# A change to a kernel

A Trainium2 kernel in raw Bass. Each change is traced through the code before it is run; then its result is given, and at the end why.

## The inputs

From the reference program:

~~~python
kernel_name = 'mk_gnn_resnorm_d2_gnn_r8_96c75d'
~~~

The reference program's inputs, by name, type and shape:

~~~text
x: float32 [12500, 64]
src: int32 [412500]
dst: int32 [412500]
edge_attr_2: float32 [412500, 2]
edge_attr_64: float32 [412500, 64]
L1_gnn_flux_Wh: float32 [3, 64, 64]
L1_gnn_flux_bh: float32 [3, 64]
L1_gnn_flux_Wo: float32 [64, 128]
L1_gnn_flux_bo: float32 [128]
L1_gnn_flux_ln_w: float32 [128]
L1_gnn_flux_ln_b: float32 [128]
L1_gnn_a_Wh: float32 [3, 64, 64]
L1_gnn_a_bh: float32 [3, 64]
L1_gnn_a_Wo: float32 [64, 64]
L1_gnn_a_bo: float32 [64]
L1_gnn_a_ln_w: float32 [64]
L1_gnn_a_ln_b: float32 [64]
~~~

## The kernel

This version passes the check below. Parts that the changes do not touch are left out, as marked.

~~~python
from contextlib import ExitStack, contextmanager
import concourse.bass as bass
import concourse.mybir as mybir
F32 = mybir.dt.float32
BF16 = mybir.dt.bfloat16
I32 = mybir.dt.int32
U8 = mybir.dt.uint8
FP8 = mybir.dt.float8e4
ALU = mybir.AluOpType
ACT = mybir.ActivationFunctionType
AX = mybir.AxisListType.X
P = 128
N = 12500
E = 412500
C = 64
K = 16
# ... lines 17 to 44 left out
JG = 14
# ... lines 46 to 50 left out
HE = 1024
TL = HE // P
HS = -(-E // HE)
SUB = HE // 2
SUBS = 2 * HS
# ... lines 56 to 60 left out
RB = 8
# ... lines 62 to 64 left out
DP = PAIRS - HQ
# ... lines 66 to 68 left out
PARTS = GC // GB
# ... lines 70 to 76 left out
DONE = (HS - RB - (HS - RB) % RB - DONE_LAG * RB) // RB
DONE_PEEL = RB + (HS - RB) % RB + DONE_LAG * RB
# ... lines 79 to 82 left out
class Chunk:
    def __init__(self, r, place, ring=NB):
        self.r, self.place, self.ring = r, place, ring
        self.c = r * ring + place
        self.b, self.b2 = place % ring, place % 2
        self.turn = r + place // ring
        self.turn2 = r * (ring // 2) + place // 2
        self.turn4 = r * (ring // 4) + place // 4
        self.fifth = r * (ring // 5) + place // 5
    def before(self):
        return Chunk(self.r, self.place - 1, self.ring)
    def back(self, k):
        return Chunk(self.r, self.place - k, self.ring)
def chunks(eng, body, total=CH, ring=NB, more=0):
    peel = ring + (total - ring) % ring + more * ring
    for c in range(peel):
        body(Chunk(0, c, ring))
    with eng.Fori(0, (total - peel) // ring) as r:
        for j in range(ring):
            body(Chunk(r, peel + j, ring))
# ... lines 103 to 122 left out
def build_program(nc, x, src, dst, nvec, fWh, fbh, fWo, fbo, flw, flb, aWh, abh, aWo, abo, alw, alb, out):
# ... lines 124 to 145 left out
    with top:
# ... lines 147 to 183 left out
        with nc.Else():
            nc.all_engine_barrier()
            with ExitStack() as ctx:
# ... lines 187 to 197 left out
                for layer, table in ((1, x), (2, X), (3, X)):
                    gcn_pass(nc, f"l{layer}", table, src_sb, keep, S, run_end)
                    node_sums(nc, f"n{layer}", S, X, run_end, carried, ident, goes_on, passes, ends_here,
# ... lines 201 to 370 left out
def find_nodes(nc, x, src, dst, nvec, XP, DST, SRC2, ET, NEAR16, BASE, BASE_F, src_f, node_ramp, rises, row_key, ident, ones,
               cnt, has, rcnt, end_idx, start_idx, beyond, src_at, near_at, slot_at, picked):
    with semaphores(nc) as sem_, ExitStack() as ctx:
# ... lines 374 to 391 left out
        base, base_i, after, gap = sb("base", [RR, 8]), sb("base_i", [RR, 8], I32), sb("after", [RR, 2], I32), sb("gap", [RR, 8])
# ... lines 393 to 420 left out
        def _(pool):
# ... lines 422 to 424 left out
            pool.iota(done_by[:, :], pattern=[[RB * HE, DONE]], base=(DONE_PEEL - RB) * HE, channel_multiplier=0,
# ... lines 426 to 692 left out
def gather_rows(pool, XP, src_at, rows, used, fetched, before, ahead=None):
# ... lines 694 to 704 left out
def first_layer(nc, SRC2, A, XP, XP2, parts, rcnt, cnt, ident, src_at, near_at, slot_at, picked, values):
    now, new = parts
    with semaphores(nc) as sem_, ExitStack() as ctx:
# ... lines 708 to 751 left out
        def _(sp):
# ... lines 753 to 768 left out
            for c in range(DP - 2, DP):
                store(Chunk(0, c, 2))
            sp.wait_ge(edge_made, HQ)
            sp.dma_start(XP2[:, 0:HQ * 6 * C], new[:, 0:2 * HQ, :].rearrange("p j c -> p (j c)")).then_inc(tabled, 16)
            for c in range(DP - 3, DP):
                table(Chunk(0, c, 2))
# ... lines 775 to 778 left out
        def _(dve):
# ... lines 780 to 788 left out
            def mean(o, sums, at):
                o.link(dve.tensor_reduce(xw[:, :, :], sums, AX, ALU.add))
# ... lines 791 to 832 left out
            trim(Chunk(0, 0, 2 * PARTS))
            chunks(dve, step, DP - 1, 2 * PARTS)
            step(Chunk(0, DP - 1, 2 * PARTS), False)
            for c in range(DP - 2, DP):
                finish(Chunk(0, c, 2 * PARTS))
        @block.tensor
        def _(pe):
# ... lines 840 to 844 left out
            def turn(h):
                pe.wait_ge(masked, h.c + 1)
                if not early(h, 1):
                    pe.wait_ge(slots_ready, h.c)
                for i in range(2):
                    mm = pe.matmul(turned_ps[:, i, :], picked[:, h.place % PICKS, :, :, i].rearrange("p j s -> p (j s)"),
                                   ident_bf[:, :], start=True, stop=True)
                mm.then_inc(turned, 1)
# ... lines 853 to 880 left out
            turn(Chunk(0, 0, 2 * PARTS))
            chunks(pe, step, DP - 1, 2 * PARTS)
            step(Chunk(0, DP - 1, 2 * PARTS), False)
            last = Chunk(0, DP - 1, 2 * PARTS)
# ... lines 885 to 887 left out
            for at in range(2 * J):
                dense(last, at // J, at % J)
        @block.scalar
        def _(act):
# ... lines 892 to 913 left out
            list_slots(Chunk(0, 0, 2))
            chunks(act, step, DP - 1, 2)
            step(Chunk(0, DP - 1, 2), False)
# ... lines 917 to 923 left out
def edge_sums(pe, b, sel, rows, edge_acc, sel_ready, fetched, edge_made, used, layer):
    m = b.place % PARTS
    pe.wait_ge(fetched[b.b2], 16 * 2 * GB * (layer * BLKS // 2 + b.turn2 + 1))
    pe.wait_ge(sel_ready, layer * BLKS + b.c + 1)
    if m == 0 and not early(b, 1):
        pe.wait_ge(edge_made, layer * HQ + b.fifth)
# ... lines 930 to 946 left out
        self.turn = h.r * ((2 * PARTS + 2) // RN) + place // RN
# ... lines 948 to 953 left out
def later_layers(nc, A, XP2, XP3, parts, rcnt, src_at, near_at, values, x, T5, Y3, eps_col, ident,
                 fWh, fbh, fWo, fbo, flw, flb, aWh):
    with semaphores(nc) as sem_, ExitStack() as ctx:
# ... lines 957 to 986 left out
        names = "squares rooted normed turned x_ready h_ready m_ready y_ready y_done o_ready o_used sq_ready var2 std_ready row_done y3_done x_copied"
# ... lines 988 to 997 left out
        def _(act):
# ... lines 999 to 1022 left out
            def node(it):
                act.wait_ge(sems["squares"], it.n + 1)
# ... lines 1025 to 1044 left out
        def _(sp):
            def load(h, layer):
                b = (h.b2 + layer) % 2
                if layer or not early(h, 2):
                    sp.wait_ge(summed, layer * DP + h.c - 1)
# ... lines 1050 to 1066 left out
            for c in range(DP - 4, DP):
                for it in items(Chunk(0, c, 2 * PARTS)):
# ... lines 1069 to 1072 left out
        def _(pe):
            def turn(it):
                pe.wait_ge(sems["normed"], it.n + 1)
                if from_item(it, 1):
                    pe.wait_ge(sems["x_ready"], it.n)
                pe.transpose(tp, xn[:, it.slot, :, :].rearrange("p j c -> p (j c)"), ident[:, :]).then_inc(sems["turned"], 1)
# ... lines 1079 to 1087 left out
            def last(it):
# ... lines 1089 to 1094 left out
            stages = (turn, first, lambda it: hidden(it, 1), lambda it: hidden(it, 2), last)
            def step(h, layer):
                b, now = (h.b2 + layer) % 2, parts[1 - layer]
                pe.wait_ge(brought[b], 16 * (layer * ((DP + 1 - b) // 2) + h.turn2 + 1))
                if not early(h, 2):
                    pe.wait_ge(made, layer * DP + h.c - 1)
                elif layer:
                    pe.wait_ge(made, layer * DP)
                    pe.wait_ge(edge_made, layer * HQ)
                pe.sem_inc(issued, 1)
                due = items(h.back(1)) if layer and not early(h, 1) else []
                for at in range(2 * J):
                    half, j = at // J, at % J
                    if at == J and not early(h, 1):
                        edge_sums(pe, h.back(1), sel, rows, edge_acc, sel_ready, fetched, edge_made, used, layer)
                    for it, begin in zip(due[::-1], (120, 20)):
                        if at >= begin and (at - begin) % 18 == 0 and (at - begin) // 18 < len(stages):
                            stages[(at - begin) // 18](it)
# ... lines 1113 to 1119 left out
            for it in items(Chunk(0, DP - 1, 2 * PARTS)):
                for run in stages:
                    run(it)
        @block.vector
        def _(dve):
# ... lines 1125 to 1133 left out
            def mean(o, sums, at, done):
                o.link(dve.tensor_reduce(xw[:, :, :], sums, AX, ALU.add))
# ... lines 1136 to 1150 left out
            for c in range(2):
                step(Chunk(0, c, 2 * PARTS))
# ... lines 1153 to 1168 left out
            for c in range(2, 2 * PARTS + 1):
                step(Chunk(0, c, 2 * PARTS))
            with dve.Fori(0, (DP - 1 - 2 * PARTS) // (2 * PARTS)) as r:
                for p in range(2 * PARTS):
                    step(Chunk(r, 2 * PARTS + 1 + p, 2 * PARTS))
# ... lines 1174 to 1205 left out
            def norm(it, sums, done):
# ... lines 1207 to 1210 left out
                oi.link(dve.tensor_reduce(xw[:, :, :], sums, AX, ALU.add))
# ... lines 1212 to 1214 left out
                def root():
                    dve.sem_inc(sems["squares"], 1)
# ... lines 1217 to 1219 left out
                layer_norm(oi, dve, own, square[:, :, :], stat[:, :], mean_col[:, :], eps_col, root, C)
# ... lines 1221 to 1239 left out
            nodes(Chunk(0, DP - 1, 2 * PARTS))
# ... lines 1241 to 1313 left out
                o.link(dve.tensor_copy(run_end[:, 0:C], carry[:, :]))
def mend(nc, sem_, ctx, tag, S, width, run_end, carried, ident, goes_on, passes, ends_here, lead_idx, mended):
    sem = lambda name: sem_(f"{tag}_m_{name}")
    sb = lambda name, shape, dt=F32: ctx.enter_context(nc.sbuf_tensor(f"{tag}_m_{name}", shape, dt))
    parts = [(lo, min(lo + P, width)) for lo in range(0, width, P)]
    n = len(parts)
    turned_ps = [ctx.enter_context(nc.psum_tensor(f"{tag}_m_turned{i}", [P, P], F32)) for i in range(n)]
    back_ps = [ctx.enter_context(nc.psum_tensor(f"{tag}_m_back{i}", [P, P], F32)) for i in range(n)]
    arriving = sb("arriving", [P, n, P])
    coming = sb("coming", [P, n, P])
    turned, swept, turned_back, order, set_ = (sem(s) for s in ("turned", "swept", "turned_back", "order", "set"))
    def pe_part(pe):
        for i, (lo, hi) in enumerate(parts):
            pe.transpose(turned_ps[i][0:hi - lo, :], run_end[:, lo:hi], ident[:, :]).then_inc(turned, 1)
        for i, (lo, hi) in enumerate(parts):
            w = hi - lo
            pe.wait_ge(swept, i + 1)
            pe.transpose(back_ps[i][:, 0:w], coming[0:w, i, :], ident[0:w, 0:w]).then_inc(turned_back, 1)
    def dve_part(dve):
        o = Chain(dve, order)
        for i, (lo, hi) in enumerate(parts):
            w = hi - lo
            dve.wait_ge(turned, i + 1)
            o.link(dve.memset(arriving[0:w, i, 0:1], 0.0))
            o.link(dve.tensor_tensor(arriving[0:w, i, 1:P], turned_ps[i][0:w, 0:P - 1], goes_on[0:w, 1:P], ALU.mult))
            o.link(dve.tensor_tensor_scan(coming[0:w, i, :], passes[0:w, :], arriving[0:w, i, :], 0.0, ALU.mult, ALU.add))
            dve.tensor_tensor(coming[0:w, i, :], coming[0:w, i, :], ends_here[0:w, :], ALU.mult).then_inc(swept, 1)
        for i, (lo, hi) in enumerate(parts):
            dve.wait_ge(turned_back, i + 1)
            dve.tensor_copy(carried[:, lo:hi], back_ps[i][:, 0:hi - lo]).then_inc(set_, 1)
    def pool_part(pool):
        pool.wait_ge(set_, n)
        pool.indirect_dma_start(S, bass.IndirectOffsetOnAxis(ap=lead_idx[:, 0:1], axis=0), carried[:, 0:width], None,
                                compute_op=ALU.add).then_inc(mended, 16)
        pool.wait_ge(mended, 16)
    return pe_part, dve_part, pool_part
def node_sums(nc, tag, S, X, run_end, carried, ident, goes_on, passes, ends_here, lead_idx, end_idx, rcnt):
    with semaphores(nc) as sem_, ExitStack() as ctx:
        sem = lambda name: sem_(f"{tag}_{name}")
        sb = lambda name, shape, dt=F32: ctx.enter_context(nc.sbuf_tensor(f"{tag}_{name}", shape, dt))
        sums = sb("sums", [P, J, C])
        mended, scaled, stored = sem("mended"), sem("scaled"), sem("stored")
        fetched = [sem(f"fetched{g}") for g in range(NG)]
        block = ctx.enter_context(nc.Block())
        pe_part, dve_part, pool_part = mend(nc, sem_, ctx, tag, S, C, run_end, carried, ident, goes_on,
                                            passes, ends_here, lead_idx, mended)
        @block.tensor
        def _(pe):
            pe_part(pe)
        @block.vector
        def _(dve):
            dve_part(dve)
            for g in range(NG):
                js = slice(g * JG, (g + 1) * JG)
                dve.wait_ge(fetched[g], 16 * JG)
                dve.tensor_tensor(sums[:, js, :], sums[:, js, :],
                                  rcnt[:, js].unsqueeze(2).broadcast_to([P, JG, C]), ALU.mult).then_inc(scaled, 1)
        @block.gpsimd
        def _(pool):
            pool_part(pool)
            for j in range(J):
                pool.indirect_dma_start(sums[:, j, :], None, S,
                                        bass.IndirectOffsetOnAxis(ap=end_idx[:, j:j + 1], axis=0))\
                    .then_inc(fetched[j // JG], 16)
        @block.sync
        def _(sp):
            for g in range(NG):
                sp.wait_ge(scaled, g + 1)
                sp.dma_start(X.rearrange("(j p) c -> p j c", p=P)[:, g * JG:(g + 1) * JG, :],
                             sums[:, g * JG:(g + 1) * JG, :]).then_inc(stored, 16)
            sp.wait_ge(stored, 16 * NG)
def layer_norm(o, dve, h, sq, stat, mean, eps_col, root, n):
    G = h.shape[1]
    wide = lambda col: col.unsqueeze(2).broadcast_to([P, G, n])
    o.link(dve.tensor_reduce(mean, h, AX, ALU.add))
    o.link(dve.tensor_scalar(mean, mean, 1.0 / n, None, ALU.mult))
    o.link(dve.tensor_tensor(h, h, wide(mean), ALU.subtract))
    o.link(dve.tensor_tensor(sq, h, h, ALU.mult))
    o.link(dve.tensor_reduce(stat, sq, AX, ALU.add))
    root()
# ... lines 1394 to 1400 stand in the diff
        sem = lambda name: sem_(f"edge_{name}")
        sb = lambda name, shape, dt=F32: ctx.enter_context(nc.sbuf_tensor(f"edge_{name}", shape, dt))
        ps = lambda name, shape: ctx.enter_context(nc.psum_tensor(f"edge_{name}", shape, F32))
        rows = sb("rows", [P, RB, TL, W5])
        et = sb("et", [P, RB, 4, TL])
        near = sb("near", [WK, 4, HE], BF16)
        yd = sb("yd", [WK, 4, 2, 3 * C], BF16)
        sel_t = sb("sel_t", [WK, 2, HE], BF16)
        sel = sb("sel", [P, RB, 3, TL, NW])
        sel_r = sb("sel_r", [P, 2, TL, NW])
        yc = sb("yc", [P, 2, TL, C])
        hT = [sb(f"h{i}", [P, 2, 4 * P]) for i in range(3)]
        z, zx = sb("z", [P, 2, TL, W6]), sb("zx", [P, 2, TL, W6])
        sq = sb("sq", [P, TL, C])
        ssq = sb("ssq", [P, 2, TL])
        seg = sb("seg", [P, RB, W6])
        base_i = sb("base_i", [1, SUBS + 2], I32)
        base_f = sb("base_f", [P, SUBS + 2])
        gap = sb("gap", [P, SUBS])
        edge_of = sb("edge_of", [P, SUBS, 4])
        edge_now = sb("edge_now", [P, 2, 2, 4])
        in_quad = sb("in_quad", [P, 4])
        ramp = sb("ramp", [P, NW])
        thirds, part_id = sb("thirds", [P, NW]), sb("part_id", [P, 1])
        node_of = sb("node_of", [P, 1])
        W = sb("W", [P, 2, P])
        WO = sb("WO", [P, P])
        wo = sb("wo", [P, C])
        wmean = sb("wmean", [P, 1])
        bo = sb("bo", [P, C])
        bo_rest = sb("bo_rest", [P, C])
        bo_parts = sb("bo_parts", [P, 3, C], BF16)
        bo3 = sb("bo3", [P, TL, C], BF16)
        ones = sb("ones", [P, P], BF16)
        bh = sb("bh", [P, 3])
        node_sums, own = sb("node_sums", [P, 2, 4, W6]), sb("own", [P, 2, W5])
        res, mix, done_sq = sb("res", [P, 2, C]), sb("mix", [P, 2, C]), sb("done_sq", [P, 2, C])
        done_stat, done_mean, eps4_col = sb("done_stat", [P, 2]), sb("done_mean", [P, 2]), sb("eps4_col", [P, 1])
        alw_b, alb_b = sb("alw", [P, C]), sb("alb", [P, C])
        tp, zp = ps("tp", [P, 4 * P]), ps("zp", [P, TL, C])
        mp = [ps(f"mp{i}", [P, 4 * P]) for i in range(2)]
        seg_ps = [ps(f"seg{u}", [P, 512]) for u in range(2)]
        names = ("cleared loaded setup order_a order_b ramps issued y_made tp_made sel_made h0_made h1_made h2_made m1_made m2_made "
                 "zp_made z_made zp_used sq_made ssq_made std_made scaled seg_made seg_out stored padded storing base_in "
                 "done_in done_used done_squares done_rooted done_made done_out order_c")
        sems = {k: sem(k) for k in names.split()}
        ring = lambda name, n: [sem(f"{name}{b}") for b in range(n)]
        et_in, gathered = ring("et_in", RB), ring("gathered", RB)
        near_in, yd_in = ring("near_in", 4), ring("yd_in", 4)
        n_loaded = 16 * (2 * (2 + 3 + 1) + 4)
        block = ctx.enter_context(nc.Block())
        @block.sync
        def _(sp):
            L = sems["loaded"]
            sp.dma_start(base_i[:, :], BASE.rearrange("(o s) -> o s", o=1)[:, 0:SUBS + 2]).then_inc(sems["base_in"], 16)
            for c in range(AHEAD):
                sp.dma_start(et[:, c, :, :].rearrange("p f t -> p (f t)"),
                             ET[:, c % 4, c // 4 * 4 * TL:(c // 4 + 1) * 4 * TL]).then_inc(et_in[c], 16)
            sp.wait_ge(sems["cleared"], 3)
            for half in range(2):
                r = slice(C * half, C * half + C)
                for i in range(2):
                    sp.dma_start(W[r, i, r], aWh[i + 1, :, :]).then_inc(L, 16)
                for i in range(3):
                    sp.dma_start(bh[r, i:i + 1], abh[i, :].rearrange("(c o) -> c o", o=1)).then_inc(L, 16)
                sp.dma_start(wo[r, :], aWo).then_inc(L, 16)
            sp.dma_start(alw_b[:, :], alw.partition_broadcast(P)).then_inc(L, 16)
            sp.dma_start(alb_b[:, :], alb.partition_broadcast(P)).then_inc(L, 16)
            sp.dma_start(bo[:, :], abo.partition_broadcast(P)).then_inc(L, 16)
            sp.dma_start(base_f[:, :], BASE_F[0:SUBS + 2].partition_broadcast(P)).then_inc(L, 16)
            sp.wait_ge(sems["base_in"], 16)
            def base_of(s):
                return sp.value_load(base_i[0:1, bass.ds(s, 1)], min_val=0, max_val=N - 1)
            def store(h, u):
                sp.wait_ge(sems["seg_out"], 2 * h.c + u + 1)
                sp.sem_inc(sems["storing"], 1)
                if u == 0 and early(h, 1):
                    sp.wait_ge(sems["padded"], 16)
                else:
                    sp.wait_ge(sems["stored"], (2 * h.c + u) * 16)
                sp.sem_inc(sems["storing"], 1)
                sp.dma_start(ACC[bass.ds(base_of(2 * h.c + u), NW), :, :].rearrange("n k c -> k n c"),
                             seg[:, h.b % 4 * 2 + u, :]).then_inc(sems["stored"], 16)
            def step(h):
                if not early(h, BACK):
                    store(h.back(BACK), 0)
# ... lines 1487 to 1495 left out
                if not early(h, BACK):
                    store(h.back(BACK), 1)
                if not early(h, DONE_PEEL):
                    turn = (h.place - DONE_PEEL) % RB
                    if turn == 0:
                        sp.wait_ge(sems["stored"], (h.c - BACK) * 2 * 16)
# ... lines 1502 to 1506 left out
                        sp.dma_start(own[:, :, :], T5.rearrange("(j p) c -> p j c", p=P)[:, bass.ds(2 * h.r, 2), :]).then_inc(sems["done_in"], 16)
                    elif turn == 7:
                        sp.wait_ge(sems["done_made"], h.r + 1)
                        sp.sem_inc(sems["storing"], 1)
                        sp.dma_start(out[bass.ds(2 * P * h.r, 2 * P), :].rearrange("(j p) c -> p j c", p=P), res[:, :, :]).then_inc(sems["done_out"], 16)
            chunks(sp, step, HS, RB, DONE_LAG)
            for c in range(HS - BACK, HS):
                for u in range(2):
                    store(Chunk(0, c, RB), u)
            sp.wait_ge(sems["stored"], 2 * HS * 16)
            sp.wait_ge(sems["done_out"], DONE * 16 + 16)
        @block.gpsimd
        def _(pool):
            small = dict(allow_small_or_imprecise_dtypes=True)
            pool.iota(ramp[:, :], pattern=[[1, NW]], base=0, channel_multiplier=0, **small).then_inc(sems["ramps"], 1)
            pool.iota(thirds[:, :], pattern=[[3, NW]], base=3, channel_multiplier=0, **small).then_inc(sems["ramps"], 1)
            pool.iota(part_id[:, :], pattern=[[1, 1]], base=0, channel_multiplier=1, **small).then_inc(sems["ramps"], 1)
            pool.iota(in_quad[:, :], pattern=[[-NW, 4]], base=0, channel_multiplier=1, **small).then_inc(sems["ramps"], 1)
            def step(h):
                pool.wait_ge(et_in[h.b], 16 * (h.turn + 1))
                if not early(h, RB):
                    pool.wait_ge(sems["seg_made"], 2 * (h.c - RB + 1))
                pool.sem_inc(sems["issued"], 1)
                for t in range(TL):
                    pool.indirect_dma_start(rows[:, h.b, t, :], None, T5,
                                            bass.IndirectOffsetOnAxis(ap=et[:, h.b, 0, t:t + 1].bitcast(I32), axis=0))\
                        .then_inc(gathered[h.b], 16)
            chunks(pool, step, HS, RB)
        @block.tensor
        def _(pe):
            pe.wait_ge(sems["setup"], 1)
            def turn(h):
                pe.wait_ge(sems["y_made"], h.c + 1)
                pe.wait_ge(sems["sel_made"], h.c + 1)
                pe.wait_ge(yd_in[h.b % 4], 32 * (h.turn4 + 1))
                if not early(h, 1):
                    pe.wait_ge(sems["h0_made"], h.c)
                for pr in range(4):
                    to = tp[:, pr * P:(pr + 1) * P]
                    pe.matmul(to, yc[:, h.b % 2, 2 * pr:2 * pr + 2, :].rearrange("p t c -> p (t c)"), ident[:, :], is_transpose=True, start=True, stop=False)
                    for e in range(2):
                        t = 2 * pr + e
                        mm = pe.matmul(to, yd[:, h.b % 4, pr // 2, (1 - e) * C:(3 - e) * C], sel_t[:, h.b % 2, t * P:(t + 1) * P],
                                       start=False, stop=(e == 1))
                mm.then_inc(sems["tp_made"], 1)
            def layer(h, i):
                pe.wait_ge(sems[f"h{i - 1}_made"], h.c + 1)
                if not early(h, 1):
                    pe.wait_ge(sems[f"h{i}_made"], h.c)
                pe.matmul(mp[i - 1][:, :], W[:, i - 1, :], hT[i - 1][:, h.b % 2, :], start=True, stop=True)\
                    .then_inc(sems[f"m{i}_made"], 1)
            def last(h):
                pe.wait_ge(sems["h2_made"], h.c + 1)
                if not early(h, 1):
                    pe.wait_ge(sems["zp_used"], h.c)
                pe.matmul(zp[:, :, :].rearrange("p t c -> p (t c)"), ones[:, :], bo3[:, :, :].rearrange("p t c -> p (t c)"),
                          start=True, stop=False)
                for pr in range(4):
                    mm = pe.matmul(zp[:, 2 * pr:2 * pr + 2, :].rearrange("p t c -> p (t c)"), hT[2][:, h.b % 2, pr * P:(pr + 1) * P],
                                   WO[:, :], start=False, stop=(pr == 3))
                mm.then_inc(sems["zp_made"], 1)
            def sums(h):
                pe.wait_ge(sems["scaled"], h.c + 1)
                for u in range(2):
                    if not early(h, 1):
                        pe.wait_ge(sems["seg_out"], 2 * h.c + u - 1)
                    into = lambda q, w=W6: seg_ps[u][q * NW:(q + 1) * NW, 0:w]
                    for k in range(4):
                        t = 4 * u + k
                        row, first = rows[:, h.b, t, :], k == 0
                        pe.matmul(into(0), sel[:, h.b, 1, t, :], row[:, X_F0:X_F0 + W6], start=first, stop=False, tile_position=(0, 0))
                        pe.matmul(into(1), sel[:, h.b, 0, t, :], row[:, 0:W6], start=first, stop=False, tile_position=(0, NW))
                        pe.matmul(into(2), sel_r[:, h.b % 2, t, :], z[:, h.b % 2, t, :], start=first, stop=False, tile_position=(0, 2 * NW))
                        pe.matmul(into(3), sel_r[:, h.b % 2, t, :], zx[:, h.b % 2, t, :], start=first, stop=False, tile_position=(0, 3 * NW))
                        pe.matmul(into(0), sel[:, h.b, 2, t, :], row[:, X_F1:X_F1 + W6], start=False, stop=False, tile_position=(0, 0))
                    if u or not early(h, 1):
                        pe.wait_ge(sems["seg_out"], 2 * h.c + u)
                    before = seg[:, (h.b * 2 + u - 1) % RB, :]
                    for q in range(4):
                        mm = pe.matmul(seg_ps[u][q * NW:q * NW + 1, 0:W6], edge_now[:, h.b % 2, u, q:q + 1], before, start=False, stop=True,
# ... lines 1587 to 1602 stand in the diff
            act.dma_start(ACC[N:NP, :, :].rearrange("n k c -> n (k c)"),
                          seg[0:NP - N, 0:4, :].rearrange("p s c -> p (s c)")).then_inc(sems["padded"], 16)
            act.wait_ge(sems["padded"], 16)
            def take_y(h):
                act.wait_ge(gathered[h.b], 16 * TL * (h.turn + 1))
                if not early(h, 2):
                    act.wait_ge(sems["tp_made"], h.c - 1)
                act.activation(yc[:, h.b % 2, :, :], rows[:, h.b, :, X_Y:X_Y + C], ACT.Copy).then_inc(sems["y_made"], 1)
            def relu(h, i):
                act.wait_ge(sems["tp_made" if i == 0 else f"m{i}_made"], h.c + 1)
                if not early(h, 2):
                    act.wait_ge(sems["zp_made" if i == 2 else f"m{i + 1}_made"], h.c - 1)
                act.activation(hT[i][:, h.b % 2, :], (tp, mp[0], mp[1])[i][:, :], ACT.Relu, bias=bh[:, i:i + 1])\
                    .then_inc(sems[f"h{i}_made"], 1)
            def squares(h):
                act.wait_ge(sems["zp_made"], h.c + 1)
                if not early(h, 2):
                    act.wait_ge(sems["seg_made"], 2 * (h.c - 1))
                act.activation(z[:, h.b % 2, :, 0:C], zp[:, :, :], ACT.Copy).then_inc(sems["z_made"], 1)
                act.wait_ge(sems["z_made"], h.c + 1)
                if not early(h, 1):
                    act.wait_ge(sems["ssq_made"], h.c)
                act.activation(sq[:, :, :], z[:, h.b % 2, :, 0:C], ACT.Square).then_inc(sems["sq_made"], 1)
            def root(h):
                act.wait_ge(sems["ssq_made"], h.c + 1)
                act.activation(ssq[:, h.b % 2, :], ssq[:, h.b % 2, :], ACT.Sqrt, bias=eps_col[:, 0:1], scale=1.0 / C)\
                    .then_inc(sems["std_made"], 1)
            def take(h):
                for u in range(2):
                    act.wait_ge(sems["seg_made"], 2 * h.c + u + 1)
                    if not early(h, 4):
# ... lines 1634 to 1640 stand in the diff
                if not early(h, DONE_PEEL) and (h.place - DONE_PEEL) % RB == 5:
# ... lines 1642 to 1650 stand in the diff
        @block.vector
        def _(dve):
            o = Chain(dve, sems["order_a"])
            dve.memset(W[:, :, :], 0.0).then_inc(sems["cleared"], 1)
            dve.memset(WO[:, :], 0.0).then_inc(sems["cleared"], 1)
            dve.memset(yd[:, :, :, :], 0.0).then_inc(sems["cleared"], 1)
            for t in (z, zx):
                o.link(dve.memset(t[:, :, :, C:W6], 0.0))
            o.link(dve.memset(ones[:, :], 1.0))
            o.link(dve.memset(bo3[:, :, :], 0.0))
            o.link(dve.memset(edge_of[:, 0, :], 0.0))
            o.link(dve.memset(seg[:, :, :], 0.0))
            dve.wait_ge(sems["ramps"], 4)
            o.link(dve.tensor_scalar(thirds[:, :], thirds[:, :], part_id[:, 0:1], None, ALU.is_le))
            o.link(dve.tensor_reduce(node_of[:, :], thirds[:, :], AX, ALU.add))
            dve.wait_ge(sems["loaded"], n_loaded)
            o.link(dve.tensor_tensor(gap[:, :], base_f[:, 1:SUBS + 1], base_f[:, 0:SUBS], ALU.subtract))
            for q in range(4):
                o.link(dve.tensor_scalar(edge_of[:, 1:SUBS, q], gap[:, 0:SUBS - 1], in_quad[:, q:q + 1], None, ALU.is_equal))
            for t in (wo, bo):
                o.link(dve.tensor_reduce(wmean[:, :], t[:, :], AX, ALU.add))
                o.link(dve.tensor_scalar(wmean[:, :], wmean[:, :], 1.0 / C, None, ALU.mult))
                o.link(dve.tensor_scalar(t[:, :], t[:, :], wmean[:, 0:1], None, ALU.subtract))
            for half in range(2):
                r = slice(C * half, C * half + C)
                o.link(dve.tensor_copy(WO[r, r], wo[r, :]))
            split3(o, dve, bo[:, :], [bo_parts[:, i, :] for i in range(3)], bo_rest[:, :])
            for i in range(3):
                r = slice(NW * i, NW * i + 1)
                o.link(dve.tensor_copy(bo3[r, :, :], bo_parts[r, i, :].unsqueeze(1).broadcast_to([1, TL, C])))
            o.link(dve.memset(eps4_col[:, :], 4 * EPS))
            dve.sem_inc(sems["done_used"], 1)
            dve.sem_inc(sems["done_out"], 16)
            dve.sem_inc(sems["setup"], 1)
            base = o.n
            def spread(h):
                o.at(base + h.c)
                dve.wait_ge(near_in[h.b % 4], 16 * (h.turn4 + 1))
                if not early(h, 2):
                    dve.wait_ge(sems["tp_made"], h.c - 1)
                dve.tensor_scalar(sel_t[:, h.b % 2, :], near[:, h.b % 4, :], node_of[0:WK, 0:1], None, ALU.is_equal)
                dve.wait_ge(et_in[h.b], 16 * (h.turn + 1))
                if not early(h, RB):
                    dve.wait_ge(sems["seg_made"], 2 * (h.c - RB + 1))
                wide = lambda f: et[:, h.b, f, :].unsqueeze(2).broadcast_to([P, TL, NW])
                o.link(dve.tensor_tensor(sel[:, h.b, 0, :, :], ramp[:, :].unsqueeze(1).broadcast_to([P, TL, NW]), wide(1), ALU.is_equal))
                dve.tensor_tensor(sel[:, h.b, 1, :, :], sel[:, h.b, 0, :, :], wide(2), ALU.mult)
                dve.tensor_tensor(sel[:, h.b, 2, :, :], sel[:, h.b, 0, :, :], wide(3), ALU.mult).then_inc(sems["sel_made"], 1)
            ob = Chain(dve, sems["order_b"])
            def scale(h):
                ob.at(h.c)
                b = h.b % 2
                dve.wait_ge(sems["z_made"], h.c + 1)
                if not early(h, 2):
                    dve.wait_ge(sems["seg_made"], 2 * (h.c - 1))
                dve.tensor_tensor(zx[:, b, :, 0:C], zp[:, :, :], rows[:, h.b, :, 0:C], ALU.mult).then_inc(sems["zp_used"], 1)
                dve.tensor_copy(edge_now[:, b, :, :], edge_of[:, bass.ds(2 * h.c, 2), :])
                dve.wait_ge(sems["sq_made"], h.c + 1)
                dve.tensor_reduce(ssq[:, b, :], sq[:, :, :], AX, ALU.add).then_inc(sems["ssq_made"], 1)
                dve.wait_ge(sems["std_made"], h.c + 1)
                ob.link(dve.reciprocal(ssq[:, b, :], ssq[:, b, :]))
                dve.tensor_tensor(sel_r[:, b, :, :], sel[:, h.b, 0, :, :], ssq[:, b, :].unsqueeze(2).broadcast_to([P, TL, NW]), ALU.mult)\
                    .then_inc(sems["scaled"], 1)
            oc = Chain(dve, sems["order_c"])
            def done(h, turn):
                x1 = own[:, :, 0:C]
                wide = lambda col: col.broadcast_to([P, 2, C])
                each = lambda rw: rw.unsqueeze(1).broadcast_to([P, 2, C])
                own_cnt = cnt[:, bass.ds(2 * h.r, 2)].unsqueeze(2)
                if turn == 1:
                    oc.at(h.r * 20)
                    dve.wait_ge(sems["done_in"], 32 * h.r + 32)
                    dve.wait_ge(sems["done_out"], 16 * h.r + 16)
                    oc.link(dve.tensor_tensor(res[:, :, :], own[:, :, X_F0:X_F0 + C], wide(node_sums[:, :, 0, C:C + 1]), ALU.mult))
                    oc.link(dve.tensor_tensor(mix[:, :, :], own[:, :, X_F1:X_F1 + C], wide(node_sums[:, :, 0, C + 1:C + 2]), ALU.mult))
                    oc.link(dve.tensor_tensor(res[:, :, :], res[:, :, :], node_sums[:, :, 0, 0:C], ALU.add))
                    oc.link(dve.tensor_tensor(res[:, :, :], res[:, :, :], mix[:, :, :], ALU.add))
                elif turn == 2:
                    oc.link(dve.tensor_tensor(mix[:, :, :], x1, node_sums[:, :, 2, 0:C], ALU.mult))
                    oc.link(dve.tensor_tensor(mix[:, :, :], node_sums[:, :, 3, 0:C], mix[:, :, :], ALU.subtract))
# ... lines 1731 to 1753 left out
            def step(h):
                spread(h)
                if not early(h, LAG):
                    scale(h.back(LAG))
                if not early(h, DONE_PEEL):
                    done(h, (h.place - DONE_PEEL) % RB)
            chunks(dve, step, HS, RB, DONE_LAG)
            for c in range(HS - LAG, HS):
                scale(Chunk(0, c, RB))
def finish(nc, ACC, T5, out, cnt, alw, alb):
    JG, NG, J0 = JE, 2, 2 * DONE
    with semaphores(nc) as sem_, ExitStack() as ctx:
        sem = lambda name: sem_(f"end_{name}")
        sb = lambda name, shape, dt=F32: ctx.enter_context(nc.sbuf_tensor(f"end_{name}", shape, dt))
        sums = sb("sums", [P, 2, JG, 4, W6])
# ... lines 1769 to 1774 left out
        order, loaded, squares, rooted, used, done, stored = (
            sem(n) for n in ("order", "loaded", "squares", "rooted", "used", "done", "stored"))
# ... lines 1777 to 1779 left out
        def _(sp):
            sp.dma_start(alw_b[:, :], alw.partition_broadcast(P)).then_inc(loaded, 16)
            sp.dma_start(alb_b[:, :], alb.partition_broadcast(P)).then_inc(loaded, 16)
            for g in range(NG):
# ... lines 1784 to 1786 left out
                sp.dma_start(sums[:, g % 2, :, :, :].rearrange("p j k c -> p j (k c)"),
# ... lines 1788 to 1797 left out
        def _(act):
            for g in range(NG):
                act.wait_ge(squares, g + 1)
                act.activation(stat[:, :], stat[:, :], ACT.Sqrt, bias=eps4_col[:, 0:1], scale=1.0 / C).then_inc(rooted, 1)
        @block.vector
        def _(dve):
# ... lines 1804 to 1806 left out
            for g in range(NG):
                b, js = g % 2, slice(J0 + g * JG, J0 + (g + 1) * JG)
                dve.wait_ge(brought[b], 32 * (g // 2 + 1))
                sm, ow, h = sums[:, b, :, :, :], own[:, b, :, :], res[:, g * JG:(g + 1) * JG, :]
# ... lines 1811 to 1827 left out
                def root():
                    dve.sem_inc(squares, 1)
                    dve.wait_ge(rooted, g + 1)
                layer_norm(o, dve, h, sq[:, :, :], stat[:, :], mean[:, :], None, root, C)
                dve.sem_inc(done, 1)
def node_mlps(nc, x, x3, X1, T4, B, start_idx, eps_col, ident, fWh, fbh, fWo, fbo, flw, flb, aWh, alw, alb):
    PAD_J = -(-J // GP) * GP
    NGP = PAD_J // GP
    with semaphores(nc) as sem_, ExitStack() as ctx:
# ... lines 1837 to 1862 left out
        names = "cleared loaded order order2 rooted squares normed x_first x_rest turned x_ready h_ready m_ready y_ready o_ready sq_ready std_ready y_done o_used row_done x_stored var2"
# ... lines 1864 to 1895 left out
        def _(dve):
# ... lines 1897 to 1914 left out
            def norm(g):
# ... lines 1916 to 1922 left out
                def root():
                    dve.sem_inc(sems["squares"], 1)
                    dve.wait_ge(sems["rooted"], g + 1)
                layer_norm(o, dve, xr, scratch[:, 0:n, :], stat[:, 0:n], mean[:, 0:n], eps_col, root, C)
# ... lines 1927 to 1955 left out
        def _(act):
            def root(g):
                act.wait_ge(sems["squares"], g + 1)
                act.activation(stat[:, 0:real[g]], stat[:, 0:real[g]], ACT.Sqrt, bias=eps_col[:, 0:1], scale=1.0 / C)\
                    .then_inc(sems["rooted"], 1)
            root(0)
            for g in range(NGP):
# ... lines 1963 to 1969 left out
                if g + 1 < NGP:
                    root(g + 1)
# ... lines 1972 to 2017 left out
def flux_pass(nc, T4, B, NV, S4, src_sb, keep, first_dst, run_end, ident, eps_col, aWh, abh, aWo, abo):
    Q = K // 2
    H = K * C // 512
    with semaphores(nc) as sem_, ExitStack() as ctx:
# ... lines 2022 to 2040 left out
        run = sb("run", [P, 2, W4, K])
# ... lines 2042 to 2140 left out
        def _(act):
# ... lines 2142 to 2149 left out
            def turn_sums(h):
# ... lines 2151 to 2153 left out
                act.activation(row_out[:, h.b2, :, :], run[:, h.b2, :, :].rearrange("p c k -> p k c"), ACT.Copy)\
                    .then_inc(sems["turned_out"], 1)
            def layers(h):
# ... lines 2157 to 2183 left out
                act.activation(run[:, h.b2, 2 * C:W4, :].rearrange("p c k -> p k c"), nv[:, h.b, :, :], ACT.Copy)\
# ... lines 2185 to 2192 left out
            layers(Chunk(0, CH - 1))
            turn_sums(Chunk(0, CH - 1))
# ... lines 2195 to 2197 left out
        def _(dve):
# ... lines 2199 to 2238 left out
            def combine(h):
                ob.at(h.c * B_STEPS)
                by_edge = run[:, h.b2, :, :].rearrange("p c k -> p k c")
# ... lines 2242 to 2265 left out
                first = run[:, h.b2, :, 0]
                ob.link(dve.scalar_tensor_tensor(first, carry[:, :], kc[:, h.b, 0:1], first, ALU.mult, ALU.add))
                flat = run[:, h.b2, :, :].rearrange("p c k -> p (c k)")
                ob.link(dve.tensor_tensor_scan(flat, kw[:, h.b2, :, :].rearrange("p c k -> p (c k)"), flat,
                                               0.0, ALU.mult, ALU.add))
                dve.tensor_copy(carry[:, :], run[:, h.b2, :, K - 1]).then_inc(sems["summed"], 1)
# ... lines 2272 to 2276 left out
            combine(Chunk(0, CH - 1))
# ... lines 2278 to 2280 left out
def final(nc, S4, T4, X1, out, run_end, carried, ident, goes_on, passes, ends_here, lead_idx, end_idx,
          has, cnt, eps_col, alw, alb):
    with semaphores(nc) as sem_, ExitStack() as ctx:
        sem = lambda name: sem_(f"fin_{name}")
        sb = lambda name, shape, dt=F32: ctx.enter_context(nc.sbuf_tensor(f"fin_{name}", shape, dt))
        sums = sb("sums", [P, 2, JG, W4])
# ... lines 2287 to 2293 left out
        mended, order, loaded, squares, rooted, used, done, stored = (
            sem(n) for n in ("mended", "order", "loaded", "squares", "rooted", "used", "done", "stored"))
# ... lines 2296 to 2304 left out
        def _(pool):
            pool_part(pool)
            for g in range(NG):
                if g >= 2:
                    pool.wait_ge(used, g - 1)
                for jj in range(JG):
                    pool.indirect_dma_start(sums[:, g % 2, jj, :], None, S4,
# ... lines 2312 to 2328 left out
        def _(act):
            for g in range(NG):
                act.wait_ge(squares, g + 1)
                act.activation(stat[:, :], stat[:, :], ACT.Sqrt, bias=eps4_col[:, 0:1], scale=1.0 / C).then_inc(rooted, 1)
        @block.vector
        def _(dve):
# ... lines 2335 to 2338 left out
            for g in range(NG):
# ... lines 2340 to 2342 left out
                sm, ow, xg, h = sums[:, b, :, :], own[:, b, :, :], x1[:, b, :, :], res[:, js, :]
# ... lines 2344 to 2356 left out
                def root():
                    dve.sem_inc(squares, 1)
                    dve.wait_ge(rooted, g + 1)
                layer_norm(o, dve, h, sq[:, :, :], stat[:, :], mean[:, :], eps_col, root, C)
# ... lines 2361 to 2379 left out
~~~

## The check

Each version is built for the chip and then run in the instruction-level simulator with its race detector on. The run must end, and the outputs must be finite and agree with the reference within bounds. A version can fail by a data race, a semaphore race, a deadlock, NaN or inf, wrong values, a read of memory that it has not written, or a refusal by the build. The simulator fills memory that was never written with NaN and refuses most reads of bytes that still belong to an earlier tile. The race detector takes semaphore waits and drains, with what follows from them, as order. Queue order serves between TensorE's matmuls and transposes, except in the row-tile case below; on another engine it does not order a compute instruction's write after an earlier compute instruction's read, whatever the distance. It also counts as data races, when nothing orders them, two engines on one PSUM bank and 32-partition quadrant, reads included; two matmuls from different row tiles of one tiling mode into one bank and quadrant; and two Pool instructions in which different Q7 cores both read or both write the same 16 partitions, the cores being counted from each operand's start partition. A wait on an engine's compute instruction covers its earlier compute instructions. Most reads of SBUF or PSUM bytes last written under another tensor's name are refused, padding included.

## Change 1, to the kernel above

~~~diff
--- before.py
+++ after.py
@@ -1394,7 +1394,7 @@
     o.link(dve.reciprocal(stat, stat))
     o.link(dve.tensor_tensor(h, h, wide(stat), ALU.mult))
 def edge_pass(nc, T5, Y3, ET, NEAR16, BASE, BASE_F, ACC, ident, eps_col, aWh, abh, aWo, abo, cnt, alw, alb, out):
-    LAG = 5
+    LAG = 1
     BACK = 8
     AHEAD = 4
     with semaphores(nc) as sem_, ExitStack() as ctx:
@@ -1587,16 +1587,13 @@
                                        tile_position=(0, q * NW))
                     mm.then_inc(sems["seg_made"], 1)
             def step(h):
-                turn(h)
                 for k, run in stages:
                     if not early(h, k):
                         run(h.back(k))
-            stages = ((1, lambda h: layer(h, 1)), (2, lambda h: layer(h, 2)), (3, last), (4, sums))
+            stages = ((0, turn), (2, sums), (0, lambda h: layer(h, 1)), (0, lambda h: layer(h, 2)), (0, last))
             chunks(pe, step, HS, RB)
-            for c in range(HS, HS + 4):
-                for k, run in stages:
-                    if c - k < HS:
-                        run(Chunk(0, c - k, RB))
+            for c in range(HS - 2, HS):
+                sums(Chunk(0, c, RB))
         @block.scalar
         def _(act):
             act.wait_ge(sems["setup"], 1)
@@ -1634,7 +1631,6 @@
                         act.wait_ge(sems["stored"], (2 * h.c + u - 7) * 16)
                     act.activation(seg[:, (h.b * 2 + u) % RB, :], seg_ps[u][:, 0:W6], ACT.Copy).then_inc(sems["seg_out"], 1)
             def step(h):
-                take_y(h)
                 for k, run in stages:
                     if not early(h, k):
                         run(h.back(k))
@@ -1642,9 +1638,9 @@
                     act.wait_ge(sems["done_squares"], h.r + 1)
                     act.activation(done_stat[:, :], done_stat[:, :], ACT.Sqrt, bias=eps4_col[:, 0:1], scale=1.0 / C)\
                         .then_inc(sems["done_rooted"], 1)
-            stages = ((1, lambda h: relu(h, 0)), (2, lambda h: relu(h, 1)), (3, lambda h: relu(h, 2)), (4, squares), (5, take), (4, root))
+            stages = ((0, take_y), (1, squares), (0, lambda h: relu(h, 0)), (2, take), (1, root), (0, lambda h: relu(h, 1)), (0, lambda h: relu(h, 2)))
             chunks(act, step, HS, RB, DONE_LAG)
-            for c in range(HS, HS + 5):
+            for c in range(HS, HS + 2):
                 for k, run in stages:
                     if c - k < HS:
                         run(Chunk(0, c - k, RB))
~~~

### Trace

1. The hunks in order.
- Hunk 1: `LAG` goes from 5 to 1. It moves the VectorE call `scale(h.back(LAG))` and the tail `range(HS - LAG, HS)`.
- Hunk 2: the TensorE step becomes turn(h), sums(h-2), layer1(h), layer2(h), last(h), and the tail is sums of HS-2 and HS-1. It touches `tp`, `mp`, `zp`, `seg_ps` and the semaphores tp_made, m1_made, m2_made, zp_made, seg_made.
- Hunk 3: `take_y(h)` leaves the head of the ScalarE step.
- Hunk 4: the ScalarE step becomes take_y(h), squares(h-1), relu0(h), take(h-2), root(h-1), relu1(h), relu2(h), with a tail of two steps.
- No tensor, shape, operand or wait line changes. HS = ceil(412500/1024) = 403.

2. Queue order at step c.
- PE: turn(c), sums(c-2), L1(c), L2(c), last(c).
- ACT: take_y(c), squares(c-1), relu0(c), take(c-2), root(c-1), relu1(c), relu2(c), and then the done root at turn 5.
- DVE: spread(c), scale(c-1), done.
- `early` is left out. Its use reads as "chunk index below k".

3. Step 0.
- take_y(0) waits for gathered[0] ≥ 128.
- spread(0) raises sel_made to 1, and turn(0) has y_made and sel_made at 1.
- relu0(0), L1(0), relu1(0), L2(0), relu2(0) and last(0) follow in a chain, and zp_made reaches 1. Nothing blocks.

4. Step 1.
- take_y(1) is early for 2. squares(0) waits for zp_made ≥ 1, which is met, and raises z_made and sq_made to 1.
- On DVE, spread(1) runs. scale(0) waits for z_made 1, raises zp_used, waits for sq_made 1, raises ssq_made to 1 and then waits for std_made 1.
- turn(1) needs y_made 2, sel_made 2 and h0_made 1, all raised ahead of the blocked point.
- relu0(1) runs, then root(0) has ssq_made 1 and raises std_made, so scale(0) ends with scaled = 1.
- last(1) waits for zp_used ≥ 1, which is met.

5. Steady step c, tested for a cycle.
- take_y(c) needs tp_made ≥ c-1, from turn(c-2). It also needs the gather of c, which needs `seg_made ≥ 2*(c-7)`, from sums(c-8) at PE step c-6.
- squares(c-1) waits for `seg_made ≥ 2*(h.c-1)` = 2(c-2), which is sums(c-3) at PE step c-1. That one needs scaled ≥ c-2 from scale(c-3) at DVE step c-2, and take(c-4) at ACT step c-2. Both are earlier.
- squares(c-1) also needs zp_made ≥ c from last(c-1), which needs relu2(c-1) at ACT step c-1 and zp_used ≥ c-1 from DVE step c-1. Its last wait, ssq_made ≥ c-1, also comes from DVE step c-1.
- turn(c) needs spread(c), which follows scale(c-2). That needs root(c-2) at ACT step c-1.
- No wait points forward.

6. The handshake between sums(c-2) and take(c-2), with h = c-2.
- For u=0 the waits are seg_out ≥ 2h-1 and 2h, met by take(h-1) at ACT step c-1.
- For u=1 the last wait is seg_out ≥ 2h+1, which is take(h), u=0.
- ACT reaches take(h) after relu0(c), which needs turn(c), and turn(c) stands before sums on PE. take u=0 waits for seg_made ≥ 2h+1, raised by u=0. Then u=1 completes.
- root(c-1) needs ssq_made ≥ c from scale(c-1), which needs only squares(c-1) and seg_made 2(c-2).
- relu1(c) needs L1(c), which follows sums(c-2), now finished. This chain resolves.

7. SP against take.
- take(h) waits for `stored ≥ (2h+u-7)*16`, the store with index 2h+u-8, which is store(h-4, u), issued at SP step h+4 = c+2.
- Can SP reach step c+2 while compute is at step c? The loads in the SP step are in lines left out (1487 to 1495), so their waits are not visible.
- The rings give a bound. `near` and `yd` have 4 slots, so a load for a chunk at most c+2 reuses the slot of c-2, freed by turn(c-2). `et` has 8 slots with AHEAD 4, so a load for c+6 reuses the slot of c-2. The printed readers of `et` are the gathers and spread(c-2), both done.
- In the earlier order take(h) ran at ACT step h+5 and needed SP step h+4, one behind. It now needs SP two ahead.
- If SP step s loads near/yd for a chunk s+a, then store(h-4, 1), which follows the loads of step c+2, needs the slot of c+a-2 free, so turn(c+a-2) must be done. At take(c-2), turn(c) is done and turn(c+1) is not, since it stands behind sums(c-2) and needs take_y(c+1). This resolves for a ≤ 2 and blocks for a larger a.
- Only the `et` loads have a printed preload of AHEAD chunks. None is printed for near or yd, so the printed lines give no lookahead for them. The printed lines show no cycle here.

8. The done path, at place = DONE_PEEL + turn.
- At turn 7, SP step s waits for `done_made ≥ h.r + 1` after both stores of that step.
- DVE runs done(h, turn) at DVE step s0+turn, where s0 is turn 0. ACT gives done_rooted at the end of ACT step s0+5, after done_squares. The DVE work for turns 3 and later is left out. The rooted wait and done_made can come no earlier than ACT's step s0+5 ending, so they fall at a DVE turn of 5 or later.
- The suspicion is that SP blocks at s0+7 until done_made, while ACT needs later SP steps.
- take at ACT step c needs the stores of SP step c+2. ACT step s0+5 needs SP step s0+7, whose stores precede the wait, so it passes, and done_rooted is raised.
- ACT step s0+6 needs store(·, 0) of SP step s0+8, which lies behind the wait on done_made.

9. What DVE needs before done_made.
- If it is raised at turn 6: DVE step s0+6 runs scale(s0+5), which needs root(s0+5) at ACT step s0+6. root stands after take(s0+4) in that step.
- take(s0+4), u=0, waits for stored ≥ (2(s0+4)-7)*16, the store of index 2·s0, which is store(s0, 0). SP issues it at step s0+8.
- The cycle is then: SP waits for done_made; DVE done at turn 6 is behind scale(s0+5); scale waits for std_made; root is behind take; take waits for stored; SP has not issued that store. Turn 7 is caught in the same way.
- Only a done_made raised within turn 5 itself would escape. The deciding lines, 1731 to 1753, are left out. The printed placement has ACT take the root at the end of turn 5 and SP collect at turn 7, with 20 chained steps spread over the turns, which places the finish at turn 6 or 7.
- With LAG 5, DVE step s0+6 needed root(s0+1) at ACT step s0+5, whose take(s0) needed only SP step s0+4, so the earlier version had no such cycle.

10. Races.
- `zp`: the ACT read signals z_made, DVE waits on it, and last waits on zp_used.
- `tp` and `mp`: each write waits on h{i}_made of the previous chunk.
- `ssq` slot b: the reduce follows sq_made, which follows seg_made, which follows scaled of h-2.
- Each stage function keeps its own waits ahead of its accesses, counted by chunk (the done path's by ring turn), so the reordering leaves them covering the same pairs.

11. Tails. ACT steps 403 and 404 cover squares(402), root(402), take(401) and take(402). PE covers sums 401 and 402, and DVE covers scale(402). The counts reach 806.

12. Weighing. No race or illegal operand turns up. The fault is the cycle of steps 8 and 9, which holds on every schedule in the first done round, provided done_made follows the root at turn 6 or 7. The forecast is a deadlock. A pass remains possible only if turn 5 finishes the done work.

Verdict before the run: it deadlocks (chance of passing: 22 in 100).

### Result

The version deadlocked.

~~~text
DeadlockException: Deadlock detected!
simulate(): machine quiescent with 24 timeline(s) still parked — deadlock:
  Core 0: ACT waits for SP, SP waits for DVE, DVE waits for ACT.
  The program has branches, so an instruction said to be still to come may never run.
  Core 0: ACT is stuck at I-40109 (Activation, kernel.py:1632): edge_stored (Sem124) is 1120 and must be >= 1136. SP I-35509 (DMACopy, kernel.py:1482) adds 16 on each pass of its loop, and SP is stuck in that loop at I-36425; 31 more instructions would add to it.
  Core 0: SP is stuck at I-36425 (EventSemaphore, just before kernel.py:1511): edge_done_made (Sem132) 
~~~

## Trying a fix

Steps 8 and 9 found this cycle. ACT's 1136 is `take(39)`, u=0, needing the 71st store, `store(35, 0)`; 1120 counts 70. SP waits on `edge_done_made`; its value is cut off. The repair must issue that store before turn 7's wait; `BACK` restores this.

~~~diff
--- before.py
+++ after.py
@@ -1396,5 +1396,5 @@
 def edge_pass(nc, T5, Y3, ET, NEAR16, BASE, BASE_F, ACC, ident, eps_col, aWh, abh, aWo, abo, cnt, alw, alb, out):
     LAG = 1
-    BACK = 8
+    BACK = 5
     AHEAD = 4
     with semaphores(nc) as sem_, ExitStack() as ctx:
~~~

`take` now runs three steps earlier, so `BACK` drops by three. `store(h-4, u)` comes at SP step h+1, before ACT step h+2, and `store(35, 0)` at step 40, before turn 7. SP step s again needs only ACT step s-3. The wait on `stored` at turn 0 and the tail follow the name; more stores finish before `ACC` is read. Left-out loads or a race hidden by the deadlock remain the risk, a modest one. Chance of passing: 84 in 100.

The patched version passed the check.

The run confirms that `BACK = 5` removes the circular wait; the patched version was not run on a chip. It cures the fault and keeps the new stage order, but gives up slack: the stores of SP step s now need ScalarE step s-3, not s-6. The forecast's "needs only ACT step s-3" is false at turn 7, where `done_made` needs ScalarE step s-2 or later. Its "restores this" is false too: the original kernel also issued `store(35, 0)` at SP step 43, behind turn 7's wait, but there `take(39)` stood at ScalarE step 44, which `done_made` did not need. So its "must" is too strict: a later `take` would also break the circle. Putting `root` ahead of `take` would serve only if `done_made` comes by turn 6.

## Why change 1 failed

The rule comes from the code: a wait must not need an increment that stands behind it in a circle of queues.

The same wait lines stand in the original kernel. There `take` at lag 5 needed only the previous SP step, so ScalarE passed every step that `done_made` needs before it needed a store behind the `done_made` wait at turn 7.

The cycle does not depend on timing, so a chip would hang too (not run). The Trainium skill, "Debugging Trainium Hangs", names unsatisfiable semaphore waits as a cause of hangs.

The trace in hindsight. Steps 8 and 9 decided it, and they hold: `take(s0+4)`, u=0, needs a store that SP issues only behind its `done_made` wait.

Step 9 rested on left-out lines for the turn of `done_made`; the deadlock shows that it comes after turn 5. Step 7 rested on the left-out SP loads. SP got as far as turn 7 of the first done round, and the patched version ran to its end, so their lookahead blocked neither. Step 2 inferred `early` from its use. Step 5 omitted that sums(c-3) also needs take(c-3), u=0, at ScalarE step c-1, which is still earlier. Its "No wait points forward" is false: `take(c-2)` at ScalarE step c waits on `stored` for a store of SP step c+2, as step 7 says.

To carry over. When the stage lags of a hand-pipelined loop are shortened, recompute for each wait the step of the other queue that supplies its increment, including queues with an unchanged lag such as `BACK`. Test that step against waits that occur only once per ring turn, like the one on `done_made`.
